# A change to a kernel

A Trainium2 kernel in raw Bass. Each change is traced through the code before it is run; then its result is given, and at the end why.

## The inputs

From the reference program:

~~~python
kernel_name = 'mk_prb_d1_jaxref_r8_3d02a6'
~~~

The reference program's inputs, by name, type and shape:

~~~text
L0_attn_x: float32 [2, 2048, 128]
L0_attn_W_in: float32 [128, 512]
L0_attn_b_in: float32 [512]
L0_attn_W_x: float32 [256, 32]
L0_attn_b_x: float32 [32]
L0_attn_W_dt: float32 [256, 256]
L0_attn_b_dt: float32 [256]
L0_attn_W_out: float32 [256, 128]
L0_attn_b_out: float32 [128]
L0_attn_A_log: float32 [256, 16]
L0_attn_D_param: float32 [256]
L0_ffn_router_w: float32 [128, 8]
L0_ffn_router_b: float32 [8]
L0_ffn_routed_w1: float32 [8, 128, 64]
L0_ffn_routed_w3: float32 [8, 128, 64]
L0_ffn_routed_w2: float32 [8, 64, 128]
L0_ffn_shared_w1: float32 [2, 128, 64]
L0_ffn_shared_w3: float32 [2, 128, 64]
L0_ffn_shared_w2: float32 [2, 64, 128]
~~~

## The kernel

This version passes the check below.

~~~python
import concourse.bass as bass
from concourse import mybir
from contextlib import ExitStack
F32 = mybir.dt.float32
BF16 = mybir.dt.bfloat16
U32 = mybir.dt.uint32
ALU = mybir.AluOpType
ACT = mybir.ActivationFunctionType
EXP_LN_SET = "natural_log_exp_and_others"
P = 128
BATCH, SEQ, D = 2, 2048, 128
INNER, STATES = 256, 16
KD = INNER // P
EXPERTS, SHARED, H = 8, 2, 64
EPT = P // H
RT = EXPERTS // EPT
ET = (EXPERTS + SHARED) // EPT
CHUNK = 512
NT = CHUNK // P
CHUNKS = BATCH * SEQ // CHUNK
CPB = SEQ // CHUNK
PARTS = 3
BC = 2 * STATES
SPREAD = PARTS * (BC + EXPERTS)
EPS = 1e-5
BIG = 3.4028234e38
POOL_B = [1, 3, 5, 7, 10, 12, 14]
DVE_B = [s for s in range(STATES) if s not in POOL_B]
POOL_B_LAST = [5, 11]
DVE_C_LAST = [STATES - 3, STATES - 1]
C_RING, Y_RING, B_RING, BX_DVE_RING, BX_POOL_RING, H_RING = 4, 4, 2, 3, 2, 8
assert 2 * len(POOL_B) % BX_POOL_RING == 0 and 2 * len(DVE_B) % BX_DVE_RING == 0
assert 2 * len(POOL_B) % B_RING == 0
N_FIRST, N_WEIGHTS, N_SMALL = 3, 13 + PARTS, 4
ACT_STEPS, DVE_STEPS = 2 * 4, 2 * 2
SLOT = {"T0": 6, "R0": 7, "Z0": 8, "Z1": 8, "Z2": 9, "Z3": 9, "O0": 10, "A0": 10, "X0": 11, "D0": 12, "O1": 12,
        "D1": 13, "A1": 13, "O2": 14, "O3": 14, "A2": 15, "A3": 16, "A4": 17, "M0": 19, "M1": 19,
        "G0": 20, "M2": 20, "G1": 21, "G2": 21, "M3": 21, "G3": 22, "M4": 22}
JOBS = list(SLOT)
JOB_BANKS = 3
while len(JOBS) % JOB_BANKS:
    JOBS.append("--")
BANK = {job: i % JOB_BANKS for i, job in enumerate(JOBS)}
LOAD_B, SPREAD_B, BX, DECAY, SCAN, LOAD_C, TIMES_C, SUM = 1, 0, -1, -3, -4, -4, -6, -8
STATS, RSTD, NORM, FINISH_Y, TOP2, DIFF, RATIO, TOTAL, GATES, SILU_XZ = 2, 2, 4, 7, 8, 8, 9, 10, 10, 10
SAVE_BC, REST_1, PART_2, REST_2, DTU, SILU_UP = 13, 13, 14, 15, (14, 15), 19
LOAD_X, LOAD_RESIDUAL, SEND, SEND_LAST = 7, 5, 0, 4
class Chunk:
    def __init__(self, k, turn=None):
        self.k, self.turn, self.parity = k, turn, k % 2
    def __add__(self, d):
        return Chunk(self.k + d, self.turn)
    def count(self, per, more):
        v = per * self.k + more
        return v if self.turn is None else self.turn * (2 * per) + v
    @property
    def index(self):
        return self.count(1, 0)
    def since(self, k):
        return self.turn is not None or self.k >= k
    @property
    def pool_b(self):
        return POOL_B_LAST if self.turn is None and self.k == CHUNKS - 1 else POOL_B
    @property
    def dve_b(self):
        return [s for s in range(STATES) if s not in self.pool_b]
    @property
    def dve_c(self):
        return DVE_C_LAST if self.turn is None and self.k == CHUNKS - 1 else []
    def pool_c_before(self, s):
        return len([i for i in range(s) if i not in self.dve_c])
    @property
    def first(self):
        return self.turn is None and self.k == 0
    @property
    def real(self):
        return self.turn is not None or 0 <= self.k < CHUNKS
def ring_slot(c, per, k, ring):
    return (per * c.k + k) % ring
def ring_fills(c, per, k, ring):
    fills = (per * c.k + k) // ring + 1
    return fills if c.turn is None else c.turn * (2 * per // ring) + fills
class Steps:
    def __init__(self):
        self.n, self.turn, self.per = 0, None, 0
    def next(self):
        self.n += 1
        return self.n if self.turn is None else self.turn * self.per + self.n
    def enter(self, turn, per):
        self.turn, self.per, self.base = turn, per, self.n
    def leave(self, turns):
        assert self.n - self.base == self.per, (self.n - self.base, self.per)
        self.n, self.turn = self.base + turns * self.per, None
def job_before(n, job):
    i = JOBS.index(job) - JOB_BANKS
    while True:
        m = n if i >= 0 else n + -1
        before = JOBS[i % len(JOBS)]
        if before == "--" or not job_lives(m, before):
            i -= JOB_BANKS
            if m.turn is None and m.k < 0:
                return None
            if i < -len(JOBS):
                return None
            continue
        return m, before
def job_lives(n, job):
    return n.turn is not None or (0 <= n.k - 2 < CHUNKS - 1 if job[0] == "O" else n.real)
def at_state(c, slot, ahead):
    return c + (slot + ahead) // STATES, (slot + ahead) % STATES
def mixed_layer_program(nc, x, W_in, b_in, W_x, b_x, W_dt, b_dt, W_out, b_out, A_log, D_param,
                        router_w, router_b, routed_w1, routed_w3, routed_w2,
                        shared_w1, shared_w3, shared_w2, ident_c, rows_c, part_mask_c, iota_c, keep_c, bc_rows, out):
    x_v = x.rearrange("b s d -> (b s) d").rearrange("(c n p) d -> c p n d", n=NT, p=P)
    out_v = out.rearrange("b s d -> (b s) d").rearrange("(c n p) d -> c p n d", n=NT, p=P)
    ctx = ExitStack()
    with ctx:
        def sb(name, shape, dt=F32):
            return ctx.enter_context(nc.sbuf_tensor(name, shape, dt))
        def pb(name, shape):
            return ctx.enter_context(nc.psum_tensor(name, shape, F32))
        def sem(name):
            return ctx.enter_context(nc.semaphore(name))
        w_in = sb("w_in", [P, 2 * INNER])
        w_x3 = sb("w_x3", [P, KD, PARTS * BC])
        w_dt = sb("w_dt", [P, KD, INNER])
        w_out = sb("w_out", [P, KD, D])
        w_r = sb("w_r", [P, EXPERTS])
        w1 = sb("w1", [P, EXPERTS + SHARED, H])
        w3 = sb("w3", [P, EXPERTS + SHARED, H])
        w2 = sb("w2", [P, ET, D])
        bias_in = sb("bias_in", [P, 2 * KD])
        bias_x3 = sb("bias_x3", [SPREAD, 1])
        bias_dt = sb("bias_dt", [P, KD])
        bias_out = sb("bias_out", [1, D])
        ones = sb("ones", [1, P])
        bias_r = sb("bias_r", [P, EXPERTS])
        d_par = sb("d_par", [P, KD])
        a_log = sb("a_log", [P, KD, STATES])
        a_neg = sb("a_neg", [P, KD, STATES])
        ident = sb("ident", [P, P])
        selector = sb("selector", [SPREAD, STATES + RT, P], BF16)
        rows = sb("rows", [SPREAD, STATES + EXPERTS])
        part_mask = sb("part_mask", [SPREAD, 2])
        iota = sb("iota", [P, EXPERTS])
        keep = sb("keep", [P, 2, CHUNKS])
        minus_half = sb("minus_half", [P, NT])
        minus_one = sb("minus_one", [P, NT])
        eps = sb("eps", [P, NT])
        seat = sb("seat", [P, 1])
        x_t = sb("x_t", [P, 2, NT, D])
        x_res = sb("x_res", [P, NT, D])
        stats = sb("stats", [P, NT, 6])
        mean_var = sb("mean_var", [P, NT, 2])
        var_eps = sb("var_eps", [P, NT])
        rstd = sb("rstd", [P, NT])
        minus_mean = sb("minus_mean", [P, NT])
        shift = sb("shift", [P, NT])
        xn = sb("xn", [P, NT, D])
        xn_t = sb("xn_t", [P, CHUNK])
        logits = sb("logits", [P, NT, EXPERTS])
        top = sb("top", [P, NT, 8])
        top_at = sb("top_at", [P, NT, 8], U32)
        top_f = sb("top_f", [P, NT, 2])
        diff = sb("diff", [P, NT])
        ratio = sb("ratio", [P, NT])
        total = sb("total", [P, NT])
        gate = sb("gate", [P, NT, 2])
        pick = sb("pick", [P, NT, 2, EXPERTS])
        gates3 = sb("gates3", [P, NT, PARTS, EXPERTS])
        xz = sb("xz", [P, 2, 2 * KD, CHUNK])
        up = sb("up", [P, ET, CHUNK])
        hid = sb("hid", [P, 2, ET, CHUNK])
        rest = sb("rest", [SPREAD, CHUNK])
        part = sb("part", [SPREAD, CHUNK], BF16)
        parts = sb("parts", [SPREAD, 2, CHUNK], BF16)
        soft = sb("soft", [P, KD, CHUNK])
        dt = sb("dt", [P, 2, KD, CHUNK])
        dtu = sb("dtu", [P, 2, KD, CHUNK])
        yz = sb("yz", [P, KD, CHUNK])
        out_sb = sb("out_sb", [P, NT, D])
        carry = sb("carry", [P, KD, STATES])
        h_ring = sb("h_ring", [P, KD, H_RING, CHUNK])
        bx_dve = sb("bx_dve", [P, BX_DVE_RING, KD, CHUNK])
        bx_pool = sb("bx_pool", [P, BX_POOL_RING, KD, CHUNK])
        b_sb = sb("b_sb", [P, B_RING, CHUNK])
        c_sb = sb("c_sb", [P, C_RING, CHUNK])
        hc = sb("hc", [P, Y_RING, KD, CHUNK])
        y_ps = pb("y_ps", [P, KD, CHUNK])
        decay_ps = pb("decay_ps", [P, KD, CHUNK])
        b_ps = pb("b_ps", [P, CHUNK])
        job_ps = [pb(f"job_ps{i}", [P, CHUNK]) for i in range(JOB_BANKS)]
        last_ps = job_ps + [b_ps]
        assert len(last_ps) == NT
        s_ident = sem("identity_loaded")
        s_first = sem("first_loads")
        s_weights = sem("weights_loaded")
        s_small = sem("small_loaded")
        s_selector = sem("selector_made")
        s_x = [sem("x_even_loaded"), sem("x_odd_loaded")]
        s_res = sem("residual_loaded")
        s_half = sem("minus_half_set")
        s_biasx = sem("bias_x_loaded")
        s_nobias = sem("gates_bias_zeroed")
        s_a = sem("a_ready")
        s_stats = sem("stats_ready")
        s_vareps = sem("var_eps_ready")
        s_rstd = sem("rstd_ready")
        s_shift = sem("shift_ready")
        s_xn = sem("xn_ready")
        s_T = sem("transposed")
        s_xnT = sem("xn_t_ready")
        s_R = sem("logits_done")
        s_logits = sem("logits_read")
        s_diff = sem("diff_ready")
        s_top = sem("top_two_found")
        s_ratio = sem("ratio_ready")
        s_total = sem("total_ready")
        s_gate1 = sem("gate_1_ready")
        s_gate2 = sem("gate_2_ready")
        s_pick = sem("picks_weighted")
        s_gates = sem("gates_ready")
        s_Z = sem("in_proj_done")
        s_xz = sem("in_proj_read")
        s_A = sem("w1_done")
        s_up = sem("w1_read")
        s_silu = sem("silu_done")
        s_upsilu = sem("up_silu_done")
        s_X = sem("x_dbl_done")
        s_xdbl = sem("x_dbl_read")
        s_p1 = sem("part1_ready")
        s_r1 = sem("rest1_ready")
        s_p2 = sem("part2_ready")
        s_parts = sem("parts_ready")
        s_D = sem("dt_proj_done")
        s_relu = sem("dt_proj_read")
        s_soft = sem("softplus_ready")
        s_dt = sem("dt_ready")
        s_dtu = sem("dtu_ready")
        s_M = sem("w3_done")
        s_hid = sem("hid_ungated")
        s_gated = sem("hid_gated")
        s_Bps = sem("b_spread")
        s_Gps = sem("gate_spread")
        s_saved = sem("bc_saved")
        s_Bsb = [sem(f"b_loaded_{i}") for i in range(B_RING)]
        s_Csb = [sem(f"c_loaded_{i}") for i in range(C_RING)]
        s_bxd = sem("bx_by_dve")
        s_bxp = sem("bx_by_pool")
        s_decay = sem("decay_ready")
        s_scan = sem("scanned")
        s_carry = sem("carry_ready")
        s_hc = sem("hc_ready")
        s_hc_dve = sem("hc_by_dve")
        s_sum = sem("summed")
        s_skip = sem("skip_added")
        s_yz = sem("yz_ready")
        s_O = sem("out_proj_done")
        s_out = sem("out_added")
        s_sent = sem("out_sent")
        s_dve = sem("dve_step")
        s_act = sem("act_step")
        block = ctx.enter_context(nc.Block())
        def whole_run(eng, main, steps=None, per=0, first=1, last=CHUNKS - 2):
            chunks = [Chunk(k) for k in range(-1, CHUNKS + 1)]
            pairs = (last - first + 1) // 2
            for c in chunks[:first + 1]:
                main(c)
            with eng.Fori(0, pairs) as turn:
                if steps:
                    steps.enter(turn, per)
                main(Chunk(first, turn))
                main(Chunk(first + 1, turn))
                if steps:
                    steps.leave(pairs)
            for c in chunks[last + 2:]:
                main(c)
        @block.sync
        def _(sp):
            def load_x(c):
                if c.since(2):
                    sp.wait_ge(s_xn, c.count(1, -1))
                sp.dma_start(x_t[:, c.parity], x_v[c.index]).then_inc(s_x[c.parity], 16)
            def load_residual(c):
                if c.since(1):
                    sp.wait_ge(s_sent, c.count(16, 0))
                sp.dma_start(x_res[:], x_v[c.index]).then_inc(s_res, 16)
            def send(c):
                sp.wait_ge(s_out, c.count(NT, NT))
                sp.dma_start(out_v[c.index], out_sb[:]).then_inc(s_sent, 16)
            def save_bc(n):
                sp.wait_ge(s_xdbl, n.count(1, 1))
                sp.dma_start(bc_rows[n.parity], rest[0:BC, :]).then_inc(s_saved, 16)
            def load_b(c, s):
                k = c.pool_b.index(s)
                if k == 0 and c.turn is None:
                    sp.wait_ge(s_saved, c.count(16, 16))
                if k >= B_RING or c.since(1):
                    sp.wait_ge(s_bxp, c.count(len(POOL_B), k + 1 - B_RING))
                i = ring_slot(c, len(POOL_B), k, B_RING)
                sp.dma_start(b_sb[:, i], bc_rows[c.parity, s:s + 1, :].to_broadcast([P, CHUNK])
                             ).then_inc(s_Bsb[i], 16)
            def load_c(c, s):
                if s >= C_RING or c.since(1):
                    sp.wait_ge(s_hc, c.count(STATES, s + 1 - C_RING))
                sp.dma_start(c_sb[:, s % C_RING],
                             bc_rows[c.parity, STATES + s:STATES + s + 1, :].to_broadcast([P, CHUNK])
                             ).then_inc(s_Csb[s % C_RING], 16)
            def main(c):
                n = c + 1
                for slot in range(STATES):
                    if slot == (SEND if c.k < CHUNKS else SEND_LAST) and (c + -2).real:
                        send(c + -2)
                    d, s = at_state(c, slot, LOAD_B)
                    if d.real and s in d.pool_b:
                        load_b(d, s)
                    d, s = at_state(c, slot, LOAD_C)
                    if d.real:
                        load_c(d, s)
                    if slot == SAVE_BC and n.real:
                        save_bc(n)
                    if slot == LOAD_X and (n + 1).real and (n + 1).since(2):
                        load_x(n + 1)
                    if slot == LOAD_RESIDUAL and (c + -1).real:
                        load_residual(c + -1)
            load_x(Chunk(0))
            sp.dma_start(ident[:], ident_c).then_inc(s_ident, 16)
            for dst, src in [
                (w_r[:], router_w), (w_in[:], W_in), (iota[:], iota_c),
            ]:
                sp.dma_start(dst, src).then_inc(s_first, 16)
            for dst, src in [
                (w1[:, 0:EXPERTS, :], routed_w1.rearrange("e d h -> d e h")),
                (w1[:, EXPERTS:, :], shared_w1.rearrange("e d h -> d e h")),
                *[(w_x3[:, :, q * BC:(q + 1) * BC], W_x.rearrange("(k p) n -> p k n", p=P)) for q in range(PARTS)],
                (rows[:], rows_c), (part_mask[:], part_mask_c),
                (w_dt[:], W_dt.rearrange("(k p) n -> p k n", p=P)),
                (w3[:, 0:EXPERTS, :], routed_w3.rearrange("e d h -> d e h")),
                (w3[:, EXPERTS:, :], shared_w3.rearrange("e d h -> d e h")),
                (keep[:], keep_c), (d_par[:], D_param),
                (bias_out[:], b_out.rearrange("(a d) -> a d", a=1)),
                (w_out[:], W_out.rearrange("(k p) n -> p k n", p=P)),
                (w2[:, 0:RT, :], routed_w2.rearrange("(j e) h d -> (e h) j d", e=EPT)),
                (w2[:, RT, :], shared_w2.rearrange("e h d -> (e h) d")),
            ]:
                sp.dma_start(dst, src).then_inc(s_weights, 16)
            load_x(Chunk(1))
            whole_run(sp, main, first=2, last=CHUNKS - 3)
            send(Chunk(CHUNKS - 1))
            sp.wait_ge(s_sent, 16 * CHUNKS)
            sp.wait_ge(s_saved, 16 * CHUNKS)
        @block.gpsimd
        def _(pool):
            def inverse_deviation(n):
                pool.wait_ge(s_stats, n.count(1, 1))
                pool.tensor_tensor(minus_mean[:], mean_var[:, :, 0], minus_one[:], ALU.mult)
                pool.tensor_tensor(var_eps[:], mean_var[:, :, 1], eps[:], ALU.add).then_inc(s_vareps, 1)
                pool.wait_ge(s_vareps, n.count(1, 1))
                pool.tensor_tensor(rstd[:], var_eps[:], minus_half[:], ALU.pow).then_inc(s_rstd, 1)
                pool.wait_ge(s_rstd, n.count(1, 1))
                pool.tensor_tensor(shift[:], minus_mean[:], rstd[:], ALU.mult).then_inc(s_shift, 1)
            def wide(ap):
                return ap.unsqueeze(3).to_broadcast([P, NT, 2, EXPERTS])
            def second_less_first(n):
                pool.wait_ge(s_top, n.count(1, 1))
                pool.tensor_tensor(diff[:], top[:, :, 1], top[:, :, 0], ALU.subtract).then_inc(s_diff, 1)
                pool.tensor_copy(top_f[:], top_at[:, :, 0:2]).then_inc(s_diff, 1)
            def gates(n):
                pool.wait_ge(s_gate1, n.count(1, 1))
                pool.tensor_tensor(gate[:, :, 1], ratio[:], gate[:, :, 0], ALU.mult).then_inc(s_gate2, 1)
                pool.wait_ge(s_gate2, n.count(1, 1))
                pool.tensor_tensor(pick[:], pick[:], wide(gate[:]), ALU.mult).then_inc(s_pick, 1)
                pool.wait_ge(s_pick, n.count(1, 1))
                for q in range(PARTS):
                    ins = pool.tensor_tensor(gates3[:, :, q], pick[:, :, 0], pick[:, :, 1], ALU.add)
                ins.then_inc(s_gates, 1)
            def make_selectors():
                pool.wait_ge(s_weights, 16 * N_WEIGHTS)
                pool.tensor_copy(selector[:, 0:STATES], rows[:, 0:STATES].unsqueeze(2).to_broadcast([SPREAD, STATES, P])
                                 ).then_inc(s_selector, 1)
                pool.tensor_copy(selector[:, STATES:].rearrange("r j (e h) -> r (j e) h", e=EPT),
                                 rows[:, STATES:].unsqueeze(2).to_broadcast([SPREAD, EXPERTS, H])).then_inc(s_selector, 1)
            def dt_times_u(n, k):
                pool.wait_ge(s_dt, n.count(KD, k + 1))
                pool.tensor_tensor(dtu[:, n.parity, k], dt[:, n.parity, k], xz[:, n.parity, k],
                                   ALU.mult).then_inc(s_dtu, 1)
            def bx(c, s):
                k = c.pool_b.index(s)
                if k == 0:
                    pool.wait_ge(s_dtu, c.count(KD, KD))
                i, loads = ring_slot(c, len(POOL_B), k, B_RING), ring_fills(c, len(POOL_B), k, B_RING)
                pool.wait_ge(s_Bsb[i], loads * 16)
                before = (c.pool_b if k >= BX_POOL_RING else POOL_B)[k - BX_POOL_RING]
                if k >= BX_POOL_RING:
                    pool.wait_ge(s_scan, c.count(KD * STATES, KD * (before + 1)))
                elif c.since(1):
                    pool.wait_ge(s_scan, c.count(KD * STATES, KD * (before + 1 - STATES)))
                pool.tensor_tensor(bx_pool[:, ring_slot(c, len(POOL_B), k, BX_POOL_RING)], dtu[:, c.parity],
                                   b_sb[:, i].unsqueeze(1).to_broadcast([P, KD, CHUNK]),
                                   ALU.mult).then_inc(s_bxp, 1)
            def h_times_c(c, s):
                loads = STATES // C_RING
                pool.wait_ge(s_Csb[s % C_RING], c.count(16 * loads, 16 * (s // C_RING + 1)))
                pool.wait_ge(s_scan, c.count(KD * STATES, KD * (s + 1)))
                if s >= Y_RING or c.since(1):
                    pool.wait_ge(s_sum, c.count(STATES, s + 1 - Y_RING))
                pool.tensor_tensor(hc[:, s % Y_RING], h_ring[:, :, s % H_RING],
                                   c_sb[:, s % C_RING].unsqueeze(1).to_broadcast([P, KD, CHUNK]),
                                   ALU.mult).then_inc(s_hc, 1)
            def main(c):
                for slot in range(STATES):
                    n = c + 1
                    d, s = at_state(c, slot, BX)
                    if d.real and s in d.pool_b:
                        bx(d, s)
                    if slot == RSTD and n.real:
                        inverse_deviation(n)
                    if slot == DIFF and n.real:
                        second_less_first(n)
                    if slot == GATES and n.real:
                        gates(n)
                        if n.first:
                            make_selectors()
                    if slot in DTU and n.real:
                        dt_times_u(n, DTU.index(slot))
                    d, s = at_state(c, slot, TIMES_C)
                    if d.real and s not in d.dve_c:
                        h_times_c(d, s)
            for q in range(PARTS):
                pool.dma_start(bias_x3[q * BC:(q + 1) * BC, :], b_x.rearrange("(n a) -> n a", a=1)
                               ).then_inc(s_biasx, 16)
            pool.memset(minus_half[:], -0.5).then_inc(s_half, 1)
            pool.memset(eps[:], EPS).then_inc(s_half, 1)
            pool.memset(minus_one[:], -1.0).then_inc(s_half, 1)
            pool.wait_ge(s_half, 3)
            whole_run(pool, main)
        @block.scalar
        def _(act):
            steps = Steps()
            def normalise(n):
                act.wait_ge(s_shift, n.count(1, 1))
                for t in range(NT):
                    ins = nc.scalar.activation(xn[:, t], x_t[:, n.parity, t], ACT.Identity,
                                               scale=rstd[:, t:t + 1], bias=shift[:, t:t + 1])
                ins.then_inc(s_xn, 1)
            def transposed_rows(n):
                act.wait_ge(s_T, n.count(1, 1))
                nc.scalar.copy(xn_t[:], job_ps[BANK["T0"]][:]).then_inc(s_xnT, 1)
            def decay_rates():
                act.wait_ge(s_small, 16 * N_SMALL)
                nc.scalar.activation(a_neg[:], a_log[:], ACT.Exp).then_inc(s_a, 1)
                act.wait_ge(s_a, 1)
                nc.scalar.activation(a_neg[:], a_neg[:], ACT.Copy, scale=-1.0).then_inc(s_a, 1)
            def input_projection(n, m):
                if m == 0 and n.since(2):
                    act.wait_ge(s_yz, n.count(1, -1))
                if m == 0 and n.first:
                    decay_rates()
                act.wait_ge(s_Z, n.count(2 * KD, m + 1))
                nc.scalar.activation(xz[:, n.parity, m], job_ps[BANK[f"Z{m}"]][:], ACT.Identity,
                                     bias=bias_in[:, m:m + 1]).then_inc(s_xz, 1)
            def expert_up(n, j):
                act.wait_ge(s_A, n.count(ET, j + 1))
                nc.scalar.copy(up[:, j], job_ps[BANK[f"A{j}"]][:]).then_inc(s_up, 1)
            def first_part(n):
                if n.first:
                    act.wait_ge(s_biasx, 16 * PARTS)
                    act.wait_ge(s_nobias, 1)
                act.wait_ge(s_X, n.count(1, 1))
                nc.scalar.activation(rest[:], job_ps[BANK["X0"]][0:SPREAD, :], ACT.Identity,
                                     bias=bias_x3[:, 0:1]).then_inc(s_xdbl, 1)
                act.wait_ge(s_xdbl, n.count(1, 1))
                nc.scalar.copy(part[:], rest[:]).then_inc(s_p1, 1)
            def second_part(n):
                act.wait_ge(s_r1, n.count(1, 1))
                nc.scalar.copy(part[:], rest[:]).then_inc(s_p2, 1)
            def softplus_begin(n, k):
                ps = job_ps[BANK[f"D{k}"]]
                act.wait_ge(s_D, n.count(KD, k + 1))
                nc.scalar.activation(soft[:, k], ps[:], ACT.Abs, bias=bias_dt[:, k:k + 1]).then_inc(s_act, 1)
                nc.scalar.activation(dt[:, n.parity, k], ps[:], ACT.Relu, bias=bias_dt[:, k:k + 1]).then_inc(s_relu, 1)
            def softplus_end(n, k):
                act.wait_ge(s_act, steps.next())
                nc.scalar.activation(soft[:, k], soft[:, k], ACT.Exp, scale=-1.0).then_inc(s_act, 1)
                act.wait_ge(s_act, steps.next())
                nc.scalar.activation(soft[:, k], soft[:, k], ACT.Ln, bias=1.0).then_inc(s_soft, 1)
            def silu_xz(n):
                act.wait_ge(s_xz, n.count(2 * KD, 2 * KD))
                u, z = xz[:, n.parity, 0:KD], xz[:, n.parity, KD:]
                nc.scalar.activation(u, u, ACT.Silu).then_inc(s_silu, 1)
                nc.scalar.activation(z, z, ACT.Silu).then_inc(s_silu, 1)
                nc.scalar.preload_act_table_set(EXP_LN_SET)
            def silu_up(n):
                act.wait_ge(s_up, n.count(ET, ET))
                nc.scalar.activation(up[:], up[:], ACT.Silu).then_inc(s_upsilu, 1)
                nc.scalar.preload_act_table_set(EXP_LN_SET)
            def gate_ratio(n):
                act.wait_ge(s_diff, n.count(2, 2))
                nc.scalar.activation(ratio[:], diff[:], ACT.Exp).then_inc(s_ratio, 1)
                act.wait_ge(s_ratio, n.count(1, 1))
                nc.scalar.activation(total[:], ratio[:], ACT.Identity, bias=1.0).then_inc(s_total, 1)
            def decay(c, s):
                if s == 0 and c.first:
                    act.wait_ge(s_a, 2)
                for k in range(KD):
                    if s == 0:
                        act.wait_ge(s_dt, c.count(KD, k + 1))
                    if s > 0 or c.since(1):
                        act.wait_ge(s_scan, c.count(KD * STATES, KD * (s - 1) + k + 1))
                    nc.scalar.activation(decay_ps[:, k], dt[:, c.parity, k], ACT.Exp,
                                         scale=a_neg[:, k, s:s + 1]).then_inc(s_decay, 1)
            def evacuate(n, slot):
                for job in JOBS:
                    k = int(job[1]) if job in SLOT else None
                    if SLOT.get(job) != slot - 1:
                        continue
                    if job[0] == "T":
                        transposed_rows(n)
                    if job[0] == "Z":
                        input_projection(n, k)
                    if job[0] == "A":
                        expert_up(n, k)
                    if job[0] == "X":
                        first_part(n)
                    if job[0] == "D":
                        softplus_begin(n, k)
                        softplus_end(n, k)
            def main(c):
                n = c + 1
                for slot in range(STATES):
                    d, s = at_state(c, slot, DECAY)
                    if d.real:
                        decay(d, s)
                    if c.real:
                        evacuate(c, slot + STATES)
                        if slot + STATES == SILU_UP:
                            silu_up(c)
                    if n.real and slot == PART_2:
                        second_part(n)
                    if n.real:
                        evacuate(n, slot)
                        if slot == NORM:
                            normalise(n)
                        if slot == RATIO:
                            gate_ratio(n)
                        if slot == SILU_XZ:
                            silu_xz(n)
            small = [
                (bias_in[:], b_in),
                (bias_r[:], router_b.rearrange("(a d) -> a d", a=1).to_broadcast([P, EXPERTS])),
                (bias_dt[:], b_dt), (a_log[:], A_log.rearrange("(k p) s -> p k s", p=P)),
            ]
            assert len(small) == N_SMALL
            for dst, src in small:
                act.dma_start(dst, src).then_inc(s_small, 16)
            nc.scalar.preload_act_table_set(EXP_LN_SET)
            whole_run(act, main, steps, ACT_STEPS)
        @block.vector
        def _(dve):
            V = nc.vector
            steps = Steps()
            def every_tile(ap):
                return ap.unsqueeze(1).to_broadcast([P, NT, EXPERTS])
            def norm_stats(n):
                loaded = 16 * (n.k // 2 + 1)
                dve.wait_ge(s_x[n.parity], loaded if n.turn is None else n.turn * 16 + loaded)
                for t in range(NT):
                    ins = V.bn_stats(stats[:, t], x_t[:, n.parity, t])
                ins.then_inc(s_dve, 1)
                dve.wait_ge(s_dve, steps.next())
                V.memset(seat[:], 0.0)
                for t in range(NT):
                    ins = V.bn_aggr(mean_var[:, t], stats[:, t])
                ins.then_inc(s_stats, 1)
            def route_top(n):
                if n.first:
                    dve.wait_ge(s_small, 16 * N_SMALL)
                    dve.wait_ge(s_first, 16 * N_FIRST)
                dve.wait_ge(s_R, n.count(1, 1))
                V.tensor_tensor(logits[:], job_ps[BANK["R0"]][:, 0:NT * EXPERTS].rearrange("p (t e) -> p t e", t=NT),
                                every_tile(bias_r[:]), ALU.add).then_inc(s_logits, 1)
                dve.wait_ge(s_logits, n.count(1, 1))
                V.memset(seat[:], 0.0)
                for t in range(NT):
                    ins = V.max(top[:, t], logits[:, t])
                ins.then_inc(s_dve, 1)
                dve.wait_ge(s_dve, steps.next())
                V.memset(seat[:], 0.0)
                for t in range(NT):
                    ins = V.max_index(top_at[:, t], top[:, t], logits[:, t])
                ins.then_inc(s_top, 1)
            def first_gate(n):
                dve.wait_ge(s_total, n.count(1, 1))
                V.tensor_tensor(pick[:], iota[:].unsqueeze(1).unsqueeze(1).to_broadcast([P, NT, 2, EXPERTS]),
                                top_f[:].unsqueeze(3).to_broadcast([P, NT, 2, EXPERTS]), ALU.is_equal)
                V.reciprocal(gate[:, :, 0], total[:]).then_inc(s_gate1, 1)
            def take_part_1(n):
                if n.first:
                    dve.wait_ge(s_weights, 16 * N_WEIGHTS)
                dve.wait_ge(s_saved, n.count(16, 16))
                dve.wait_ge(s_p1, n.count(1, 1))
                V.scalar_tensor_tensor(rest[:], part[:], part_mask[:, 0:1], rest[:], ALU.mult, ALU.add).then_inc(s_r1, 1)
            def take_part_2(n):
                dve.wait_ge(s_p2, n.count(1, 1))
                V.scalar_tensor_tensor(parts[:, n.parity], part[:], part_mask[:, 1:2], rest[:],
                                       ALU.mult, ALU.add).then_inc(s_parts, 1)
            def softplus_sum(n, k):
                dve.wait_ge(s_soft, n.count(KD, k + 1))
                V.tensor_tensor(dt[:, n.parity, k], dt[:, n.parity, k], soft[:, k], ALU.add).then_inc(s_dt, 1)
            def hidden(n, j):
                if j == 0:
                    dve.wait_ge(s_upsilu, n.count(1, 1))
                dve.wait_ge(s_M, n.count(ET, j + 1))
                V.tensor_tensor(hid[:, n.parity, j], job_ps[BANK[f"M{j}"]][:], up[:, j], ALU.mult).then_inc(s_hid, 1)
            def gated(n, j):
                dve.wait_ge(s_Gps, n.count(RT, j + 1))
                dve.wait_ge(s_hid, n.count(ET, j + 1))
                V.tensor_tensor(hid[:, n.parity, j], job_ps[BANK[f"G{j}"]][:], hid[:, n.parity, j],
                                ALU.mult).then_inc(s_gated, 1)
            def bx(c, s):
                k = c.dve_b.index(s)
                if k == 0:
                    dve.wait_ge(s_dtu, c.count(KD, KD))
                dve.wait_ge(s_Bps, c.count(len(DVE_B), k + 1))
                before = (c.dve_b if k >= BX_DVE_RING else DVE_B)[k - BX_DVE_RING]
                if k >= BX_DVE_RING:
                    dve.wait_ge(s_scan, c.count(KD * STATES, KD * (before + 1)))
                elif c.since(1):
                    dve.wait_ge(s_scan, c.count(KD * STATES, KD * (before + 1 - STATES)))
                V.tensor_tensor(bx_dve[:, ring_slot(c, len(DVE_B), k, BX_DVE_RING)], b_ps[:].unsqueeze(1).to_broadcast([P, KD, CHUNK]),
                                dtu[:, c.parity], ALU.mult).then_inc(s_bxd, 1)
            def scan(c, s):
                if s in c.pool_b:
                    k = c.pool_b.index(s)
                    bx_s = bx_pool[:, ring_slot(c, len(POOL_B), k, BX_POOL_RING)]
                    dve.wait_ge(s_bxp, c.count(len(POOL_B), k + 1))
                else:
                    k = c.dve_b.index(s)
                    bx_s = bx_dve[:, ring_slot(c, len(DVE_B), k, BX_DVE_RING)]
                    dve.wait_ge(s_bxd, c.count(len(DVE_B), k + 1))
                if s % H_RING == 0:
                    extra = 0 if c.turn is None and c.k == CHUNKS - 1 else s // H_RING
                    dve.wait_ge(s_carry, c.count(STATES // H_RING, 1 + extra))
                if s >= H_RING or c.since(1):
                    dve.wait_ge(s_hc, c.count(STATES, s + 1 - H_RING))
                for d in range(KD):
                    dve.wait_ge(s_decay, c.count(KD * STATES, KD * s + d + 1))
                    V.tensor_tensor_scan(h_ring[:, d, s % H_RING], decay_ps[:, d], bx_s[:, d],
                                         carry[:, d, s:s + 1], ALU.mult, ALU.add).then_inc(s_scan, 1)
            def keep_carry(c, s):
                dve.wait_ge(s_scan, c.count(KD * STATES, KD * (s + 1)))
                following = (c + 1).index
                V.tensor_scalar(carry[:, :, s + 1 - H_RING:s + 1], h_ring[:, :, :, CHUNK - 1],
                                keep[:, 0, bass.ds(following, 1)], keep[:, 1, bass.ds(following, 1)],
                                ALU.max, ALU.min).then_inc(s_carry, 1)
            def h_times_c(c, s):
                loads = STATES // C_RING
                dve.wait_ge(s_Csb[s % C_RING], c.count(16 * loads, 16 * (s // C_RING + 1)))
                dve.wait_ge(s_scan, c.count(KD * STATES, KD * (s + 1)))
                dve.wait_ge(s_sum, c.count(STATES, s + 1 - Y_RING))
                V.tensor_tensor(hc[:, s % Y_RING], h_ring[:, :, s % H_RING],
                                c_sb[:, s % C_RING].unsqueeze(1).to_broadcast([P, KD, CHUNK]),
                                ALU.mult).then_inc(s_hc_dve, 1)
            def finish_y(c):
                dve.wait_ge(s_sum, c.count(STATES, STATES))
                for k in range(KD):
                    V.scalar_tensor_tensor(y_ps[:, k], xz[:, c.parity, k], d_par[:, k:k + 1], y_ps[:, k],
                                           ALU.mult, ALU.add).then_inc(s_skip, 1)
                dve.wait_ge(s_skip, c.count(KD, KD))
                V.tensor_tensor(yz[:], y_ps[:], xz[:, c.parity, KD:], ALU.mult).then_inc(s_yz, 1)
            def add_residual(c, t):
                dve.wait_ge(s_O, c.count(NT, t + 1))
                if t == 0:
                    dve.wait_ge(s_res, c.count(16, 16))
                last = c.turn is None and c.k == CHUNKS - 1
                ps = last_ps[t] if last else job_ps[BANK[f"O{t}"]]
                V.tensor_tensor(out_sb[:, t], ps[:, 0:D], x_res[:, t], ALU.add).then_inc(s_out, 1)
            def front(n, slot):
                if slot == STATS:
                    norm_stats(n)
                if slot == TOP2:
                    route_top(n)
                if slot == TOTAL:
                    first_gate(n)
                if slot == REST_1:
                    take_part_1(n)
                if slot == REST_2:
                    take_part_2(n)
                for job, k in [(job, int(job[1])) for job in JOBS if SLOT.get(job) == slot - 1]:
                    if job[0] == "M":
                        hidden(n, k)
                    if job[0] == "G":
                        gated(n, k)
                for k in range(KD):
                    if slot == SLOT[f"D{k}"] + 2:
                        softplus_sum(n, k)
            def main(c):
                n = c + 1
                for slot in range(STATES):
                    d, s = at_state(c, slot, SCAN)
                    if d.real:
                        scan(d, s)
                        if (s + 1) % H_RING == 0 and (d + 1).real:
                            keep_carry(d, s)
                    d, s = at_state(c, slot, BX)
                    if d.real and s in d.dve_b:
                        bx(d, s)
                    d, s = at_state(c, slot, TIMES_C)
                    if d.real and s in d.dve_c:
                        h_times_c(d, s)
                    if c.real:
                        front(c, slot + STATES)
                    if n.real:
                        front(n, slot)
                    if slot == FINISH_Y and (c + -1).real:
                        finish_y(c + -1)
                    for t in range(NT):
                        if slot == SLOT[f"O{t}"] + 1 and (c + -1).real:
                            add_residual(c + -1, t)
            V.memset(bias_x3[PARTS * BC:SPREAD, :], 0.0).then_inc(s_nobias, 1)
            V.memset(ones[:], 1.0)
            V.memset(carry[:], 0.0).then_inc(s_carry, 1)
            whole_run(dve, main, steps, DVE_STEPS)
        @block.tensor
        def _(pe):
            mm = nc.tensor.matmul
            def bank_for(n, job):
                found = job_before(n, job)
                if found:
                    m, before = found
                    kind, j = before[0], int(before[1])
                    if kind == "T":
                        pe.wait_ge(s_xnT, m.count(1, 1))
                    elif kind == "R":
                        pe.wait_ge(s_logits, m.count(1, 1))
                    elif kind == "Z":
                        pe.wait_ge(s_xz, m.count(2 * KD, j + 1))
                    elif kind == "A":
                        pe.wait_ge(s_up, m.count(ET, j + 1))
                    elif kind == "O":
                        pe.wait_ge(s_out, m.count(NT, j + 1 - 2 * NT))
                    elif kind == "X":
                        pe.wait_ge(s_xdbl, m.count(1, 1))
                    elif kind == "D":
                        pe.wait_ge(s_relu, m.count(KD, j + 1))
                    elif kind == "M":
                        pe.wait_ge(s_hid, m.count(ET, j + 1))
                    elif kind == "G":
                        pe.wait_ge(s_gated, m.count(RT, j + 1))
                return job_ps[BANK[job]]
            def project_experts(c, t, ps):
                if t == 0:
                    pe.wait_ge(s_gated, c.count(RT, RT))
                    pe.wait_ge(s_hid, c.count(ET, ET))
                mm(ps, ones[:], bias_out[:], start=True, stop=False)
                for j in range(ET):
                    mm(ps, hid[:, c.parity, j, t * P:(t + 1) * P], w2[:, j], start=False, stop=False)
            def project_scan(c, t, ps):
                if t == 0:
                    pe.wait_ge(s_yz, c.count(1, 1))
                for k in range(KD):
                    ins = mm(ps, yz[:, k, t * P:(t + 1) * P], w_out[:, k], start=False, stop=(k == KD - 1))
                ins.then_inc(s_O, 1)
            def front_job(n, job):
                ps = bank_for(n, job)
                u = xz[:, n.parity]
                kind, j = job[0], int(job[1])
                if kind == "T" and n.first:
                    pe.wait_ge(s_ident, 16)
                if kind == "R" and n.first:
                    pe.wait_ge(s_first, 16 * N_FIRST)
                if kind == "A" and j == 0 and n.first:
                    pe.wait_ge(s_weights, 16 * N_WEIGHTS)
                if kind == "T":
                    pe.wait_ge(s_xn, n.count(1, 1))
                    for t in range(NT):
                        ins = nc.tensor.transpose(ps[:, t * P:(t + 1) * P], xn[:, t], ident[:])
                    ins.then_inc(s_T, 1)
                if kind == "R":
                    pe.wait_ge(s_xnT, n.count(1, 1))
                    for t in range(NT):
                        ins = mm(ps[:, t * EXPERTS:(t + 1) * EXPERTS], xn_t[:, t * P:(t + 1) * P], w_r[:],
                                 start=True, stop=True)
                    ins.then_inc(s_R, 1)
                if kind == "Z":
                    mm(ps[:], w_in[:, j * P:(j + 1) * P], xn_t[:], start=True, stop=True).then_inc(s_Z, 1)
                if kind == "A":
                    mm(ps[:], w1[:, EPT * j:EPT * (j + 1)], xn_t[:], start=True, stop=True).then_inc(s_A, 1)
                if kind == "O":
                    project_experts(n + -2, j, ps[:, 0:D])
                    project_scan(n + -2, j, ps[:, 0:D])
                if kind == "X":
                    pe.wait_ge(s_silu, n.count(2, 1))
                    pe.wait_ge(s_gates, n.count(1, 1))
                    for k in range(KD):
                        mm(ps[0:PARTS * BC, :], w_x3[:, k], u[:, k], start=(k == 0), stop=(k == KD - 1))
                    for t in range(NT):
                        ins = mm(ps[PARTS * BC:SPREAD, t * P:(t + 1) * P],
                                 gates3[:, t].rearrange("p q e -> p (q e)"), ident[:], start=True, stop=True)
                    ins.then_inc(s_X, 1)
                if kind == "D":
                    for k in range(KD):
                        ins = mm(ps[:], w_dt[:, k, j * P:(j + 1) * P], u[:, k], start=(k == 0), stop=(k == KD - 1))
                    ins.then_inc(s_D, 1)
                if kind == "M":
                    mm(ps[:], w3[:, EPT * j:EPT * (j + 1)], xn_t[:], start=True, stop=True).then_inc(s_M, 1)
                if kind == "G":
                    pe.wait_ge(s_parts, n.count(1, 1))
                    mm(ps[:], selector[:, STATES + j], parts[:, n.parity], start=True, stop=True).then_inc(s_Gps, 1)
            def spread_b(c, s):
                k = c.dve_b.index(s)
                if k == 0 and c.first:
                    pe.wait_ge(s_selector, 2)
                if k == 0:
                    pe.wait_ge(s_parts, c.count(1, 1))
                if k > 0 or c.since(1):
                    pe.wait_ge(s_bxd, c.count(len(DVE_B), k))
                mm(b_ps[:], selector[:, s], parts[:, c.parity], start=True, stop=True).then_inc(s_Bps, 1)
            def sum_states(c, s):
                if s in c.dve_c:
                    pe.wait_ge(s_hc_dve, c.dve_c.index(s) + 1)
                else:
                    pe.wait_ge(s_hc, c.count(STATES, c.pool_c_before(s) + 1))
                if s == 0 and c.since(1):
                    pe.wait_ge(s_yz, c.count(1, 0))
                for d in range(KD):
                    ins = mm(y_ps[:, d], ident[:], hc[:, s % Y_RING, d], start=(s == 0), stop=(s == STATES - 1))
                ins.then_inc(s_sum, 1)
            def jobs(n, slot):
                for job in JOBS:
                    if SLOT.get(job) == slot and job_lives(n, job):
                        front_job(n, job)
            def last_output(slot):
                c = Chunk(CHUNKS - 1)
                if slot == 0:
                    pe.wait_ge(s_bxd, c.count(len(DVE_B), len(c.dve_b)))
                for t in range(NT):
                    if slot == 0:
                        project_experts(c, t, last_ps[t][:, 0:D])
                    if slot == FINISH_Y:
                        project_scan(c, t, last_ps[t][:, 0:D])
            def main(c):
                for slot in range(STATES):
                    if c.k == CHUNKS:
                        last_output(slot - 1)
                    d, s = at_state(c, slot, SUM)
                    if d.real and s > 0:
                        sum_states(d, s)
                    e, i = at_state(c, slot, SPREAD_B)
                    last = e.turn is None and e.k == CHUNKS - 1
                    if e.real and i in e.dve_b and not last:
                        spread_b(e, i)
                    jobs(c, slot + STATES)
                    jobs(c + 1, slot)
                    if d.real and s == 0:
                        sum_states(d, s)
                    if e.real and i in e.dve_b and last:
                        spread_b(e, i)
            whole_run(pe, main, first=2, last=CHUNKS - 3)
_INS = ["L0_attn_x", "L0_attn_W_in", "L0_attn_b_in", "L0_attn_W_x", "L0_attn_b_x", "L0_attn_W_dt", "L0_attn_b_dt",
        "L0_attn_W_out", "L0_attn_b_out", "L0_attn_A_log", "L0_attn_D_param", "L0_ffn_router_w", "L0_ffn_router_b",
        "L0_ffn_routed_w1", "L0_ffn_routed_w3", "L0_ffn_routed_w2", "L0_ffn_shared_w1", "L0_ffn_shared_w3",
        "L0_ffn_shared_w2"]
def _constants(np):
    rows = np.zeros((SPREAD, STATES + EXPERTS), np.float32)
    mask = np.zeros((SPREAD, 2), np.float32)
    for q in range(PARTS):
        for s in range(STATES):
            rows[q * BC + s, s] = 1
        for e in range(EXPERTS):
            rows[PARTS * BC + q * EXPERTS + e, STATES + e] = 1
        for r in (slice(q * BC, (q + 1) * BC), slice(PARTS * BC + q * EXPERTS, PARTS * BC + (q + 1) * EXPERTS)):
            mask[r, 0] = -1.0 if q >= 1 else 0.0
            mask[r, 1] = -1.0 if q >= 2 else 0.0
    keep = np.zeros((P, 2, CHUNKS), np.float32)
    for c in range(CHUNKS):
        if c % CPB:
            keep[:, 0, c], keep[:, 1, c] = -BIG, BIG
    iota = np.tile(np.arange(EXPERTS, dtype=np.float32), (P, 1))
    return [("ident", np.eye(P, dtype=np.float32)), ("rows", rows), ("part_mask", mask), ("iota", iota),
            ("keep", keep)]
def kernel(**inputs):
    import numpy as _np
    import concourse.bacc as _bacc
    from concourse.bass_utils import run_bass_kernel_spmd as _run
    nc = _bacc.Bacc("TRN2", target_bir_lowering=False, num_devices=1)
    arrays, args = {}, []
    data = {n: _np.asarray(inputs[n]) for n in _INS}
    for n in ("L0_attn_b_in", "L0_attn_b_dt", "L0_attn_D_param"):
        data[n] = data[n].reshape(-1, P).T
    for name, a in list(data.items()) + _constants(_np):
        a = _np.ascontiguousarray(a)
        arrays[f"in_{name}_dram"] = a
        args.append(nc.dram_tensor(f"in_{name}_dram", a.shape, mybir.dt.from_np(a.dtype), kind="ExternalInput").ap())
    args.append(nc.dram_tensor("bc_rows", (2, BC, CHUNK), F32, kind="Internal").ap())
    args.append(nc.dram_tensor("out_dram", (BATCH, SEQ, D), F32, kind="ExternalOutput").ap())
    mixed_layer_program(nc, *args)
    r = _run(nc, [arrays], core_ids=[0])
    return r.results[0]["out_dram"]
~~~

## The check

Each version is built for the chip and then run in the instruction-level simulator with its race detector on. The run must end, and the outputs must be finite and agree with the reference within bounds. A version can fail by a data race, a semaphore race, a deadlock, NaN or inf, wrong values, a read of memory that it has not written, or a refusal by the build. The simulator fills memory that was never written with NaN and refuses most reads of bytes that still belong to an earlier tile.

## Change 1, to the kernel above

~~~diff
--- before.py
+++ after.py
@@ -33,18 +33,18 @@
 assert 2 * len(POOL_B) % B_RING == 0
 N_FIRST, N_WEIGHTS, N_SMALL = 3, 13 + PARTS, 4
 ACT_STEPS, DVE_STEPS = 2 * 4, 2 * 2
-SLOT = {"T0": 6, "R0": 7, "Z0": 8, "Z1": 8, "Z2": 9, "Z3": 9, "O0": 10, "A0": 10, "X0": 11, "D0": 12, "O1": 12,
-        "D1": 13, "A1": 13, "O2": 14, "O3": 14, "A2": 15, "A3": 16, "A4": 17, "M0": 19, "M1": 19,
+SLOT = {"T0": 6, "R0": 7, "Z0": 8, "Z1": 8, "Z2": 9, "Z3": 9, "O0": 10, "X0": 11, "D0": 12, "D1": 13,
+        "O1": 14, "O2": 15, "O3": 16, "A0": 17, "A1": 17, "A2": 18, "A3": 18, "A4": 18, "M0": 19, "M1": 19,
         "G0": 20, "M2": 20, "G1": 21, "G2": 21, "M3": 21, "G3": 22, "M4": 22}
 JOBS = list(SLOT)
 JOB_BANKS = 3
 while len(JOBS) % JOB_BANKS:
     JOBS.append("--")
 BANK = {job: i % JOB_BANKS for i, job in enumerate(JOBS)}
-LOAD_B, SPREAD_B, BX, DECAY, SCAN, LOAD_C, TIMES_C, SUM = 1, 0, -1, -3, -4, -4, -6, -8
+LOAD_B, SPREAD_B, BX, DECAY, SCAN, LOAD_C, TIMES_C, SUM = 0, 0, -1, -3, -4, -4, -6, -8
 STATS, RSTD, NORM, FINISH_Y, TOP2, DIFF, RATIO, TOTAL, GATES, SILU_XZ = 2, 2, 4, 7, 8, 8, 9, 10, 10, 10
 SAVE_BC, REST_1, PART_2, REST_2, DTU, SILU_UP = 13, 13, 14, 15, (14, 15), 19
-LOAD_X, LOAD_RESIDUAL, SEND, SEND_LAST = 7, 5, 0, 4
+LOAD_X, LOAD_RESIDUAL, SEND = 8, 7, 5
 class Chunk:
     def __init__(self, k, turn=None):
         self.k, self.turn, self.parity = k, turn, k % 2
@@ -59,14 +59,17 @@
     def since(self, k):
         return self.turn is not None or self.k >= k
     @property
+    def last(self):
+        return self.turn is None and self.k == CHUNKS - 1
+    @property
     def pool_b(self):
-        return POOL_B_LAST if self.turn is None and self.k == CHUNKS - 1 else POOL_B
+        return POOL_B_LAST if self.last else POOL_B
     @property
     def dve_b(self):
         return [s for s in range(STATES) if s not in self.pool_b]
     @property
     def dve_c(self):
-        return DVE_C_LAST if self.turn is None and self.k == CHUNKS - 1 else []
+        return DVE_C_LAST if self.last else []
     def pool_c_before(self, s):
         return len([i for i in range(s) if i not in self.dve_c])
     @property
@@ -309,14 +312,14 @@
             def main(c):
                 n = c + 1
                 for slot in range(STATES):
-                    if slot == (SEND if c.k < CHUNKS else SEND_LAST) and (c + -2).real:
-                        send(c + -2)
+                    d, s = at_state(c, slot, LOAD_C)
+                    if d.real:
+                        load_c(d, s)
                     d, s = at_state(c, slot, LOAD_B)
                     if d.real and s in d.pool_b:
                         load_b(d, s)
-                    d, s = at_state(c, slot, LOAD_C)
-                    if d.real:
-                        load_c(d, s)
+                    if slot == SEND and (c + -2).real:
+                        send(c + -2)
                     if slot == SAVE_BC and n.real:
                         save_bc(n)
                     if slot == LOAD_X and (n + 1).real and (n + 1).since(2):
@@ -672,8 +675,7 @@
                 dve.wait_ge(s_O, c.count(NT, t + 1))
                 if t == 0:
                     dve.wait_ge(s_res, c.count(16, 16))
-                last = c.turn is None and c.k == CHUNKS - 1
-                ps = last_ps[t] if last else job_ps[BANK[f"O{t}"]]
+                ps = last_ps[t] if c.last else job_ps[BANK[f"O{t}"]]
                 V.tensor_tensor(out_sb[:, t], ps[:, 0:D], x_res[:, t], ALU.add).then_inc(s_out, 1)
             def front(n, slot):
                 if slot == STATS:
@@ -715,12 +717,15 @@
                     if slot == FINISH_Y and (c + -1).real:
                         finish_y(c + -1)
                     for t in range(NT):
-                        if slot == SLOT[f"O{t}"] + 1 and (c + -1).real:
-                            add_residual(c + -1, t)
+                        for m, at in ((c + -1, slot), (c + -2, slot + STATES)):
+                            if at == SLOT[f"O{t}"] + 1 and m.real and not m.last:
+                                add_residual(m, t)
             V.memset(bias_x3[PARTS * BC:SPREAD, :], 0.0).then_inc(s_nobias, 1)
             V.memset(ones[:], 1.0)
             V.memset(carry[:], 0.0).then_inc(s_carry, 1)
-            whole_run(dve, main, steps, DVE_STEPS)
+            whole_run(dve, main, steps, DVE_STEPS, first=2, last=CHUNKS - 3)
+            for t in range(NT):
+                add_residual(Chunk(CHUNKS - 1), t)
         @block.tensor
         def _(pe):
             mm = nc.tensor.matmul
@@ -769,7 +774,7 @@
                     pe.wait_ge(s_ident, 16)
                 if kind == "R" and n.first:
                     pe.wait_ge(s_first, 16 * N_FIRST)
-                if kind == "A" and j == 0 and n.first:
+                if kind == "X" and n.first:
                     pe.wait_ge(s_weights, 16 * N_WEIGHTS)
                 if kind == "T":
                     pe.wait_ge(s_xn, n.count(1, 1))
@@ -847,14 +852,13 @@
                     if d.real and s > 0:
                         sum_states(d, s)
                     e, i = at_state(c, slot, SPREAD_B)
-                    last = e.turn is None and e.k == CHUNKS - 1
-                    if e.real and i in e.dve_b and not last:
+                    if e.real and i in e.dve_b and not e.last:
                         spread_b(e, i)
                     jobs(c, slot + STATES)
                     jobs(c + 1, slot)
                     if d.real and s == 0:
                         sum_states(d, s)
-                    if e.real and i in e.dve_b and last:
+                    if e.real and i in e.dve_b and e.last:
                         spread_b(e, i)
             whole_run(pe, main, first=2, last=CHUNKS - 3)
 _INS = ["L0_attn_x", "L0_attn_W_in", "L0_attn_b_in", "L0_attn_W_x", "L0_attn_b_x", "L0_attn_W_dt", "L0_attn_b_dt",
~~~

### Trace

1. The diff, in order.
   - `SLOT`: O1, O2, O3 move to 14, 15, 16. A0..A4 move to 17, 17, 18, 18, 18. The order of `JOBS`, and so `BANK`, changes.
   - `LOAD_B` goes from 1 to 0 (`b_sb`, `s_Bsb`, `bc_rows`). `LOAD_X` is 8, `LOAD_RESIDUAL` 7, `SEND` 5. `SEND_LAST` goes.
   - The property `last` is added and used in `pool_b`, `dve_c`, `add_residual`, the DVE main and the PE main.
   - SP main issues `load_c`, then `load_b`, then `send`.
   - DVE main: `add_residual` runs for c-1 or c-2. The last chunk leaves the loop and is added after `whole_run`, which now has first=2, last=5.
   - PE: the `s_weights` wait moves from job A0 to job X.

2. Banks. `JOBS` still holds 27 names. By index mod 3: T0 0, R0 1, Z0 2, Z1 0, Z2 1, Z3 2, O0 0, X0 1, D0 2, D1 0, O1 1, O2 2, O3 0, A0 1, A1 2, A2 0, A3 1, A4 2, M0 0, M1 1, G0 2, M2 0, G1 1, G2 2, M3 0, G3 1, M4 2. Slots never decrease along the list. M4 at 22 is issued by `jobs(c, slot + STATES)` before T0 at 6 by `jobs(c + 1, slot)`. Issue order is therefore list order, and `job_before` names each bank's true predecessor.

3. Is w_x3 loaded before X? X0 (slot 11) is the first job to use an `s_weights` tensor, and `if kind == "X" and n.first` waits 16*16 = 256. D, A, M, G follow on the same queue, so they inherit it.

4. Does `silu_up` see all of A? `evacuate` at slot 19 reads A jobs with SLOT 18. Then `silu_up(c)` at 19 waits `s_up` >= 5(c+1). PE's A3 needs A0 evacuated at ACT slot 18 (slot 2 of main(c)). ACT's decay there is state 15 of c-1, needing scan 14, which DVE does at its slot 2. DVE's earlier `bx(c, 0)` needs `spread_b(c, 0)`, issued at PE slot 0. Scan 14 needs hc(c-1,6), and Pool's hc 12 needs sum 8 at PE slot 0. No cycle appears.

5. SP `load_b` inside the loop has no `s_saved` wait of its own (`c.turn is None` fails). What orders it after the save? `load_b(c, 1)` is at slot 1, following `load_c(c-1, 13)`, which waits `s_hc` >= 16(c-1)+10, so hc(c-1,9), at Pool slot 15. Pool reached that after `dt_times_u(c, 0)`, which waits `s_dt`. DVE increments that after `take_part_1(c)` waited `s_saved`. The chain holds. Pool's `bx(c, s)` runs at slot s+1, so the later load cannot block itself.

6. Residual and output buffers, middle trip main(4). `add_residual(2,2)` comes at slot 0 (at = 16) and `add_residual(2,3)` at slot 1 (at = 17). SP `send(2)` at slot 5 waits `s_out` >= 12. `load_residual(3)` at slot 7 waits `s_sent` >= 48. `add_residual(3,0)` at slot 11 waits `s_res` >= 64. So `out_sb` and `x_res` are safe. The DVE loop starts at chunk 2, so c-2 is 0, valid; it covers 2..5 in two turns, with four `s_dve` steps each.

7. yz and hid. O3 of chunk c-2 reads yz at PE slot 0 of main(c). `finish_y(c-1)` rewrites yz at DVE slot 7, after DVE's own `s_O` wait in `add_residual(c-2, 3)` at slot 1. `hidden(c,0)` rewrites hid[c.parity] at slot 20, also after that wait. Both close on `dve.wait_ge(s_O, c.count(NT, t + 1))`.

8. The tail, where `last_output` bypasses `bank_for`. In main(7), PE issues O0 (slot 10, bank 0), O1 (slot 14, bank 1) and O2 (slot 15, bank 2) for chunk 6. In main(8), slot 0, `jobs(8, 16)` issues O3 of chunk 6 into bank 0. Its `bank_for` walks back D1 (dead for n=8), then O0, and waits `s_out` >= 25. O3's product then sits in `job_ps[0]`.

9. At slot 1 of main(8), PE runs `last_output(0)`, first in the slot. It waits `s_bxd` >= 9*7+14 = 77. `project_experts(7, 0, last_ps[0])` then waits `s_gated` >= 32 and `s_hid` >= 40 and issues `mm(ps, ones[:], bias_out[:], start=True, ...)` into `job_ps[0][:, 0:128]`, the bytes of O3. t=2 does the same to `job_ps[2]`, the bytes of O2.

10. Do those waits imply that DVE has read O2 and O3? The 77th `s_bxd` is `bx(7, 15)`, at slot 0 of DVE main(8) (BX = -1). DVE's order there is scan(7,12), bx(7,15), then `add_residual(6, 2)`. Slot 1 holds scan(7,13) and then `add_residual(6, 3)`. Both reads follow the increment being waited on. The gated and hid counts of chunk 7 were reached by slot 23 of chunk 7, which is slot 7 of main(7), earlier still.

11. Could another PE wait cover it? Slot 0's `sum_states(7, 8)` waits on hc from Pool for state 8, which depends on scan 8, well before these adds. Nothing on PE waits `s_out` >= 27 or 28. In the old layout O3 was at slot 14, its add at DVE slot 15 of main(7), ahead of `bx(7, 15)`, so the `s_bxd` wait covered all four outputs. Moving the adds past that bx removed the cover for O2 and O3. O1's add, at slot 15 of main(7), is still covered.

12. Timing: after bx(7,15), DVE still has to do the O2 add, and for O3 the two scans of state 13 come first. PE meanwhile may start writing banks 0 and 2 at once. The Trainium skill's PSUM page says a TensorE write against a VectorE read of one bank and quadrant is a collision, to be guarded by semaphore per bank. Here nothing guards it. The values could also be wrong, since the start=True matmul can replace chunk 6's tile 3 before it is read.

13. Remaining tail: `project_scan(7, t)` at slot 9 waits `s_yz` >= 8 from `finish_y(7)` at DVE slot 7. The four final adds follow DVE's whole run and wait `s_O`. SP's last `send` waits `s_out` >= 32. No hang.

14. Ranking: no build refusal or deadlock was found. The unordered PE writes of `job_ps[0]` and `job_ps[2]` against DVE's `add_residual(6, 3)` and `add_residual(6, 2)` exist on every schedule; wrong values would be only their consequence. The forecast is a data race in PSUM.

Verdict before the run: it fails with a data race (chance of passing: 4 in 100).

### Result

The version failed with a data race.

~~~text
PsumBankConflict: PSUM bank conflict (core 0): DVE READ(job_ps0) and the earlier PE WRITE(job_ps0) both use PSUM bank 5, partitions 0-31, and nothing orders them: the earlier instruction is PE instruction #832 and engine DVE is only synchronized with PE instructions through #831.
Prior Instruction I-4685 :  PE Matmult wait:S[hid_ungated]>=40 out=[dt.float32@job_ps0_set:[[512, 128], [1, 128]]] in=[dt.float32@bias_out_set:[[128, 1], [1, 128]], dt.float32@ones_set:[[128, 1], [1, 128]]] start_tensor_calc=True stop_tensor_calc=False tile_size=(32, 128) tile_position=(0, 0) 
Current Instruction I-3457 : DVE TensorTensor wait:S[out_proj_done]>=28 out=[dt.float32@out_sb_set+384:[[512, 128], [1, 128]]] in=[dt.float32@job_ps0_set:[[512, 128], [1, 128]], dt.float32@x_res_set+384:[[512, 128], [1, 128]]] op=AluOpType.add  update:S[out_added]++1
~~~

## Trying a fix

Steps 9 to 11 found this fault. In the message, PE's `hid_ungated >= 40` matmult writes `job_ps0` for chunk 7, and DVE's `out_proj_done >= 28` add still has to read O3 there. `last_output` needs `s_out >= 28`, which covers `job_ps[2]` too.

~~~diff
--- before.py
+++ after.py
@@ -840,4 +840,5 @@
                 if slot == 0:
                     pe.wait_ge(s_bxd, c.count(len(DVE_B), len(c.dve_b)))
+                    pe.wait_ge(s_out, c.count(NT, 0))
                 for t in range(NT):
                     if slot == 0:
~~~

The count is 4*7 + 0 = 28, so all chunk 6 adds finish before banks 0, 1 and 2 are rewritten; `s_bxd` still covers `b_ps`. The risk is a deadlock. O3 is issued at PE slot 0, before the wait, and DVE's add at slot 1 needs only scans through state 13, whose `s_hc` wait reaches state 5, already summed. Chunk 7's adds are not needed. A hidden second race remains possible. Chance of passing: 90 in 100.

The patched version passed the check.

The run confirms that the build, the race check and the values hold with the wait in place; the patched version was not run on a chip. It cures the fault and keeps every moved job. The writes for t=1 and t=3, whose banks `s_bxd` already covers, also come after the new wait, since they follow t=0 in PE's program order. "needs only scans through state 13" is false: the add also needs `s_O` >= 28 and follows `bx(7, 15)`.

## Why change 1 failed

A quadrant of a bank may be rewritten by another engine only after a wait or a draining barrier that implies its last read has ended. `bank_for` supplies this for listed jobs; `last_output` bypasses it. Before the change, DVE's program order, adds at slot 15 and then `bx(7, 15)`, made the `s_bxd` wait imply those reads. The change puts the adds of O2 and O3 at slots 0 and 1 of main(8), after `bx(7, 15)`, so the wait no longer implies them.

A chip could be harmed, depending on timing: the Trainium skill's PSUM page has such an overlap raise an error, and the start matmul may replace unread data.

The trace in hindsight. The forecast was right, by the true cause. Steps 9 to 11 decided it.

Step 13 is false in "`project_scan(7, t)` at slot 9": main calls `last_output(slot - 1)` and `FINISH_Y` is 7, so it is slot 8; nothing rests on it.

The result settles the `job_ps[0]` pair by name. The `job_ps[2]` pair of step 12 is not named by the message; it follows from the same order in the code, and the added wait covers both. The pass of the patched version agrees with steps 3 to 7, which found the moved `load_b`, weights wait and residual buffers sound.

To carry over. When a job or the read of its result is moved, check every path that reuses its buffer outside the usual wait: a wait on another semaphore may have covered the read only through the old program order of the reading engine.
